# A change to a kernel

A Trainium2 kernel in Tile for eight cores. Each change is traced through the code before it is run; then its result is given, and at the end why.

## The inputs

From the reference program:

~~~python
kernel_name = 'mk_prb_d1_jaxref_r4_dbcecd'
_drawn_inputs = setup_float32
def setup_float32(seed: int=0):
    np.random.seed(seed)
    _w = jnp.asarray
    def _L0_attn_setup():
        import jax, jax.numpy as jnp
        import numpy as np
        B, L, D_IN, D_OUT, H, WIN = (1, 512, 256, 256, 16, 64)
        D_H = D_OUT // H
        key = jax.random.key(0)
        ks = jax.random.split(key, 5)
        s = 0.02
        return {'x': jax.random.normal(ks[0], (B, L, D_IN), dtype=jnp.float32), 'Wq': jax.random.normal(ks[1], (D_IN, D_OUT), dtype=jnp.float32) * s, 'Wk': jax.random.normal(ks[2], (D_IN, D_OUT), dtype=jnp.float32) * s, 'Wv': jax.random.normal(ks[3], (D_IN, D_OUT), dtype=jnp.float32) * s, 'Wo': jax.random.normal(ks[4], (D_OUT, D_IN), dtype=jnp.float32) * s}
    _L0_attn_in = _L0_attn_setup()
    def _L0_ffn_setup():
        import jax, jax.numpy as jnp
        import numpy as np
        EPS = 1e-06
        LN_EPS = 1e-05
        def _absmean_core(W):
            gamma = jnp.mean(jnp.abs(W)) + EPS
            Ws = W / gamma
            Wq = jnp.sign(Ws) * jnp.minimum(jnp.round(jnp.abs(Ws)), 1.0)
            return (Wq, gamma)
        @jax.custom_vjp
        def absmean(W):
            return _absmean_core(W)[0]
        def _absmean_fwd(W):
            Wq, gamma = _absmean_core(W)
            return (Wq, gamma)
        def _absmean_bwd(gamma, g):
            return (g / gamma,)
        absmean.defvjp(_absmean_fwd, _absmean_bwd)
        def layernorm(x, w, b, eps=LN_EPS):
            mu = jnp.mean(x, axis=-1, keepdims=True)
            var = jnp.mean((x - mu) ** 2, axis=-1, keepdims=True)
            return (x - mu) * jax.lax.rsqrt(var + eps) * w + b
        key = jax.random.key(0)
        k1, k2, k3 = jax.random.split(key, 3)
        d, h = (256, 1024)
        B, T = (8, 512)
        return {'x': jax.random.normal(k1, (B, T, d), jnp.float32), 'W_fc': jax.random.normal(k2, (h, d), jnp.float32), 'ln_w': jnp.ones((h,), jnp.float32), 'ln_b': jnp.zeros((h,), jnp.float32), 'W_proj': jax.random.normal(k3, (d, h), jnp.float32)}
    _L0_ffn_in = _L0_ffn_setup()
    _d = {'L0_attn_x': _L0_attn_in['x'], 'L0_attn_Wq': _L0_attn_in['Wq'], 'L0_attn_Wk': _L0_attn_in['Wk'], 'L0_attn_Wv': _L0_attn_in['Wv'], 'L0_attn_Wo': _L0_attn_in['Wo'], 'L0_ffn_W_fc': _L0_ffn_in['W_fc'], 'L0_ffn_ln_w': _L0_ffn_in['ln_w'], 'L0_ffn_ln_b': _L0_ffn_in['ln_b'], 'L0_ffn_W_proj': _L0_ffn_in['W_proj']}
    _x0 = _d['L0_attn_x']
    _d['L0_attn_x'] = jax.random.normal(jax.random.fold_in(jax.random.key(0), 1), (8, 512, 256), dtype=_x0.dtype)
    del _x0
    return _d
def setup_float32(seed=0):
    import zlib
    import numpy as np
    out = dict(_drawn_inputs(seed))
    spreads = {'L0_ffn_ln_w': (1.0, 0.2), 'L0_ffn_ln_b': (0.0, 0.1)}
    factors = {'L0_attn_Wq': 8.0, 'L0_attn_Wk': 8.0, 'L0_attn_Wv': 8.0, 'L0_attn_Wo': 8.0}
    for name, (base, spread) in spreads.items():
        noise = np.random.default_rng([zlib.crc32(name.encode()), seed]).standard_normal(out[name].shape)
        drawn = base * np.exp(spread * noise) if base else spread * noise
        out[name] = jnp.asarray(drawn.astype(out[name].dtype))
    for name, factor in factors.items():
        out[name] = (out[name] * factor).astype(out[name].dtype)
    return out
def setup_inputs():
    return {k: jnp.asarray(v).astype(jnp.bfloat16) for k, v in setup_float32(0).items()}
~~~

## The kernel

This version passes the check below.

~~~python
import concourse.bass as bass
import concourse.tile as tile
from concourse import mybir
from concourse.libnrt import (
    PhysicalAddress,
    get_dma_mask_from_physical,
    logical_to_physical_core_id,
)
FP32 = mybir.dt.float32
BF16 = mybir.dt.bfloat16
ALU = mybir.AluOpType
ACTF = mybir.ActivationFunctionType
ENG = mybir.EngineType
ALL8 = ("core_a", "core_b", "hbm")
CHIP = [list(range(8))]
def input_shard_spec():
    return {
        "L0_attn_x": (ALL8, None, None),
        "L0_ffn_W_fc": (ALL8, None),
        "L0_ffn_W_proj": (None, ALL8),
        "L0_ffn_ln_w": (ALL8,),
        "L0_ffn_ln_b": (ALL8,),
    }
def _root_of(arm):
    r = arm.logical % 8
    return logical_to_physical_core_id(arm.logical - r, arm.node_id_4, trn_type="TRN2")
def kernel(tc, ins, outs):
    nc = tc.nc
    out = outs[0]
    x = ins["L0_attn_x"]
    with (
        tc.sbuf_pool(name="const", bufs=1) as cp,
        tc.sbuf_pool(name="big", bufs=1) as bp,
        tc.sbuf_pool(name="work", bufs=4) as wp,
        tc.psum_pool(name="psc", bufs=2) as psc,
        tc.psum_pool(name="pmm", bufs=2) as pmm,
        tc.psum_pool(name="ppc", bufs=2) as ppc,
        tc.manual_schedule(engines={ENG.PE, ENG.Activation, ENG.DVE, ENG.Pool, ENG.SP}),
    ):
        x_sb = bp.tile([128, 4, 256], BF16, name="x_sb")
        xv = x[0].rearrange("(t p) d -> p t d", p=128)
        wfc = bp.tile([128, 256], BF16, name="wfc")
        wpj = bp.tile([128, 2, 128], BF16, name="wpj")
        W = {n: bp.tile([128, 2, 256], BF16, name=n) for n in ("Wq", "Wk", "Wv", "Wo")}
        lnb = cp.tile([128, 128], BF16, name="lnb")
        lnwb = cp.tile([128, 128], BF16, name="lnwb")
        lnw = cp.tile([128, 1], BF16, name="lnw")
        def load_w(e, n):
            e.dma_start(out=W[n][:], in_=ins["L0_attn_" + n][:, :].rearrange("(c p) n -> p c n", p=128))
        def load_x(e, t):
            e.dma_start(out=x_sb[:, t], in_=xv[:, t])
        load_x(nc.sync, 0)
        load_x(nc.sync, 1)
        load_x(nc.scalar, 2)
        load_x(nc.scalar, 3)
        nc.sync.dma_start(out=wfc[:], in_=ins["L0_ffn_W_fc"][:, :])
        nc.scalar.dma_start(out=wpj[:], in_=ins["L0_ffn_W_proj"][:, :].rearrange("(c p) h -> p c h", p=128))
        load_w(nc.sync, "Wq")
        load_w(nc.scalar, "Wk")
        load_w(nc.sync, "Wv")
        nc.sync.dma_start(out=lnb[:], in_=ins["L0_ffn_ln_b"][:].unsqueeze(0).to_broadcast([128, 128]))
        nc.sync.dma_start(out=lnwb[:], in_=ins["L0_ffn_ln_w"][:].unsqueeze(0).to_broadcast([128, 128]))
        nc.sync.dma_start(out=lnw[:], in_=ins["L0_ffn_ln_w"][:].unsqueeze(1))
        load_w(nc.sync, "Wo")
        wz = cp.tile([128, 512], BF16, name="wz")
        nc.vector.memset(wz[:], 0.0)
        ones = cp.tile([128, 128], BF16, name="ones")
        nc.vector.memset(ones[:], 1.0)
        zm = cp.tile([128, 128], BF16, name="zm")
        nc.vector.memset(zm[:], 0.0)
        hm_a = cp.tile([128, 2, 4], FP32, name="hm_a")
        nc.vector.memset(hm_a[:], 0.25)
        onesf = cp.tile([128, 128], FP32, name="onesf")
        nc.vector.memset(onesf[:], 1.0)
        eps5 = cp.tile([128, 1], FP32, name="eps5")
        nc.vector.memset(eps5[:], 1e-5)
        shift = cp.tile([128, 1], FP32, name="shift")
        nc.vector.memset(shift[:], -20.0)
        xnT = bp.tile([128, 2, 512], BF16, name="xnT")
        kT = bp.tile([128, 2, 576], BF16, name="kT")
        nc.vector.memset(kT[:, :, 0:64], 0.0)
        vt = bp.tile([128, 4, 2, 16, 17], BF16, name="vt")
        nc.vector.memset(vt[:, :, 1, :, 16:17], 1.0)
        nc.vector.memset(vt[64:128, 0, 0], 0.0)
        MW = 520
        mine = bp.tile([128, MW], BF16, name="mine")
        nc.vector.memset(mine[:, 512:MW], 1.0)
        tot1 = bp.tile([128, 2], FP32, name="tot1")
        tot8 = bp.tile([128, 8, 2], FP32, name="tot8")
        every = bp.tile([128, 8, MW], BF16, name="every")
        res = [bp.tile([128, 256], BF16, name=f"res{t}") for t in range(4)]
        recv = [bp.tile([128, 8, 256], BF16, name=f"recv{t}") for t in range(4)]
        mhalf = cp.tile([128, 4], FP32, name="mhalf")
        nc.gpsimd.memset(mhalf[:], -0.5)
        ident = cp.tile([128, 128], BF16, name="ident")
        nc.gpsimd.affine_select(out=ident[:], in_=ones[:], pattern=[[-1, 128]], compare_op=ALU.is_equal,
                                fill=0.0, base=0, channel_multiplier=1)
        hm_b = cp.tile([128, 2, 4], FP32, name="hm_b")
        nc.gpsimd.affine_select(out=hm_b[:], in_=hm_a[:], pattern=[[-64, 2], [-16, 4]], compare_op=ALU.is_ge,
                                fill=0.0, base=0, channel_multiplier=1)
        hm_c = cp.tile([128, 2, 4], FP32, name="hm_c")
        nc.gpsimd.affine_select(out=hm_c[:], in_=hm_b[:], pattern=[[64, 2], [16, 4]], compare_op=ALU.is_ge,
                                fill=0.0, base=15, channel_multiplier=-1)
        mk3 = cp.tile([128, 3, 64], BF16, name="mk3")
        for r in range(2):
            p = slice(64 * r, 64 * r + 64)
            nc.gpsimd.affine_select(out=mk3[p, 0], in_=zm[p, 0:64], pattern=[[1, 64]], compare_op=ALU.is_ge,
                                    fill=-1e30, base=-1, channel_multiplier=-1)
            nc.gpsimd.affine_select(out=mk3[p, 1], in_=zm[p, 0:64], pattern=[[-1, 64]], compare_op=ALU.is_ge,
                                    fill=-1e30, base=0, channel_multiplier=1)
        mkA = mk3[:, 1:3].rearrange("p a j -> p (a j)")
        mkB = mk3[:, 0:2].rearrange("p a j -> p (a j)")
        with tc.collective(replica_groups=CHIP, shared_outs=[tot8[:], every[:]] + [r_[:] for r_ in recv], sems=6) as cc:
            junkp = psc.tile([128, 2, 512], FP32, name="junkp", tag="sc")
            for k in range(9):
                nc.tensor.matmul(junkp[:, k % 2], ones[:], wz[:], start=True, stop=True)
            st = wp.tile([128, 4, 6], FP32, name="st")
            mv = wp.tile([128, 4, 2], FP32, name="mv")
            rs = wp.tile([128, 4], FP32, name="rs")
            ve = wp.tile([128, 4], FP32, name="ve")
            xn = bp.tile([128, 4, 256], BF16, name="xn")
            hm = cp.tile([128, 4], FP32, name="hm")
            id2 = cp.tile([128, 64], BF16, name="id2")
            asum = wp.tile([128, 2], FP32, name="asum")
            junk = wp.tile([128, 256], BF16, name="junk")
            junk2 = wp.tile([128, 256], BF16, name="junk2")
            def bn(t):
                nc.vector.bn_stats(st[:, t], x_sb[:, t])
            def ag(t):
                nc.vector.bn_aggr(mv[:, t], st[:, t])
            def rstd(t):
                nc.vector.tensor_scalar(ve[:, t:t + 1], mv[:, t, 1:2], 1e-5, None, ALU.add)
                nc.gpsimd.tensor_tensor(rs[:, t:t + 1], ve[:, t:t + 1], mhalf[:, 0:1], ALU.pow)
            def norm_x(t, pool, tag):
                nc.vector.tensor_scalar(xn[:, t], x_sb[:, t], mv[:, t, 0:1], rs[:, t:t + 1], ALU.subtract, ALU.mult)
                pxt = pool.tile([128, 2, 128], BF16, name="pxt", tag=tag)
                for c in range(2):
                    nc.tensor.transpose(pxt[:, c], xn[:, t, c * 128:(c + 1) * 128], ident[:])
                nc.scalar.copy(xnT[:, :, 128 * t:128 * t + 128], pxt[:])
            nc.scalar.activation(junk[:], wfc[:], ACTF.Abs, accum_out=asum[:, 0:1])
            nc.scalar.activation(junk2[:], wpj[:].rearrange("p c h -> p (c h)"), ACTF.Abs, accum_out=asum[:, 1:2])
            bn(0)
            bn(1)
            ag(0)
            nc.vector.tensor_tensor(hm[:], hm_c[:, 0], hm_c[:, 1], ALU.add)
            rstd(0)
            ag(1)
            nc.vector.tensor_tensor(id2[:], ident[:, 0:64], ident[:, 64:128], ALU.add)
            rstd(1)
            bn(2)
            bn(3)
            ag(2)
            norm_x(0, pmm, "mm")
            rstd(2)
            ag(3)
            nc.gpsimd.tensor_copy(mk3[:, 2], mk3[:, 0])
            norm_x(1, pmm, "mm")
            rstd(3)
            ptot = psc.tile([128, 2], FP32, name="ptot", tag="sc")
            nc.tensor.matmul(ptot[:], onesf[:], asum[:], start=True, stop=True)
            nc.vector.tensor_copy(tot1[:], ptot[:])
            inc = cc.remote_dma_broadcast_einops(tot8[:], tot1[:], remote_sem=cc.sems[0], repeat="R p f -> S p R f")
            cc.wait_inc(cc.sems[0], inc, acquire=[tot8[:]])
            qm = bp.tile([128, 2, 8, 4, 64], BF16, name="qm")
            qT = bp.tile([128, 2, 512], BF16, name="qT")
            def proj_mm(g, hf, pool, tag):
                pq = pool.tile([128, 2, 256], FP32, name="pq", tag=tag)
                for a, w in enumerate(("Wq", "Wk")):
                    for c in range(2):
                        nc.tensor.matmul(pq[:, a], W[w][:, c, g * 128:(g + 1) * 128],
                                         xnT[:, c, 256 * hf:256 * hf + 256], start=c == 0, stop=c == 1)
                return pq
            def q_evac(pq, g, hf):
                nc.scalar.copy(qT[:, g, 256 * hf:256 * hf + 256], pq[:, 0])
            def k_evac(pq, g, hf):
                nc.scalar.copy(kT[:, g, 64 + 256 * hf:320 + 256 * hf], pq[:, 1])
            def q_mask(g, hf, i, eng):
                eng.tensor_scalar(qm[:, g, 4 * hf:4 * hf + 4, i, :],
                                  qT[:, g, 256 * hf:256 * hf + 256].rearrange("p (b q) -> p b q", q=64),
                                  hm[:, i:i + 1], None, ALU.mult)
            def v_mm(t):
                pv = pmm.tile([128, 256], FP32, name="pv", tag="mm")
                for c in range(2):
                    nc.tensor.matmul(pv[:], xnT[:, c, 128 * t:128 * t + 128], W["Wv"][:, c, :], start=c == 0, stop=c == 1)
                return pv
            def v_evac(pv, t):
                nc.scalar.copy(vt[:, t, 1, :, 0:16], pv[:].rearrange("p (h d) -> p h d", d=16))
                nc.gpsimd.tensor_copy(vt[0:64, t, 0], vt[0:64, t, 1])
                if t < 3:
                    nc.gpsimd.tensor_copy(vt[64:128, t + 1, 0], vt[64:128, t, 1])
            def scores(n):
                t, g = divmod(n, 2)
                ps = psc.tile([128, 2, 512], FP32, name="ps", tag="sc")
                rhs = [id2[64 * r:64 * r + 64, :].unsqueeze(1).to_broadcast([64, 4, 64]) for r in range(2)]
                rows = [slice(0, 64), slice(64, 128)]
                for bb, mk in enumerate((mkA, mkB)):
                    for r in range(2):
                        nc.tensor.matmul(ps[:, r, 256 * bb:256 * bb + 256], mk[rows[r]], rhs[r],
                                         start=bb == 0, stop=False, tile_position=(64 * r, 0))
                q = [[qm[rows[r], g, 2 * t + bb].rearrange("p i q -> p (i q)") for r in range(2)] for bb in range(2)]
                o = 64 * (2 * t + 1)
                for half, off in ((0, o), (1, o - 64)):
                    for r in range(2):
                        nc.tensor.matmul(ps[rows[half], r, 0:256], kT[rows[r], g, off:off + 64], q[0][r],
                                         start=False, stop=False, tile_position=(64 * r, 64 * half))
                for r in range(2):
                    nc.tensor.matmul(ps[:, r, 256:512], kT[rows[r], g, o:o + 128], q[1][r],
                                     start=False, stop=True, tile_position=(64 * r, 0))
                return ps
            def expo(ps):
                pr = wp.tile([128, 2, 2, 4, 64], BF16, name="pr")
                nc.scalar.activation(pr[:].rearrange("p r b i q -> p (r b i q)"), ps[:].rearrange("p r n -> p (r n)"),
                                     ACTF.Exp, bias=shift[:])
                return pr
            pcs_ = {}
            def pvmm(n, pr):
                t, g = divmod(n, 2)
                if g == 0:
                    pcs_[t] = ppc.tile([128, 2, 8, 17], FP32, name="pc", tag="pc")
                pc = pcs_[t]
                for h in range(8):
                    for bb in range(2):
                        nc.tensor.matmul(pc[64 * bb:64 * bb + 64, g, h, :], pr[:, h // 4, bb, h % 4, :],
                                         vt[:, t, bb, g * 8 + h, :], start=True, stop=True, tile_position=(0, 64 * bb))
            cxs = {}
            cT = bp.tile([128, 4, 2, 128], BF16, name="cT")
            base = bp.tile([128, 4, 256], FP32, name="base")
            rd = bp.tile([128, 4, 2, 8], FP32, name="rd")
            def norm(t):
                pc = pcs_[t]
                cx = wp.tile([128, 2, 8, 16], BF16, name="cx")
                nc.vector.reciprocal(rd[:, t], pc[:, :, :, 16])
                nc.vector.tensor_tensor(cx[:], pc[:, :, :, 0:16], rd[:, t].unsqueeze(3).to_broadcast([128, 2, 8, 16]), ALU.mult)
                cxs[t] = cx
            def ctr(t):
                pt = pmm.tile([128, 2, 128], BF16, name="pt", tag="mm")
                for g in range(2):
                    nc.tensor.transpose(pt[:, g], cxs[t][:, g].rearrange("p h d -> p (h d)"), ident[:])
                nc.vector.tensor_copy(cT[:, t], pt[:])
            def wo(t):
                po = pmm.tile([128, 256], FP32, name="po", tag="mm")
                for c in range(2):
                    nc.tensor.matmul(po[:], cT[:, t, c], W["Wo"][:, c, :], start=c == 0, stop=c == 1)
                nc.vector.tensor_tensor(base[:, t], po[:], x_sb[:, t], ALU.add)
            pr = {}
            pq00 = proj_mm(0, 0, ppc, "pc")
            q_evac(pq00, 0, 0)
            k_evac(pq00, 0, 0)
            for i in range(4):
                q_mask(0, 0, i, nc.vector)
            norm_x(2, psc, "sc")
            pq10 = proj_mm(1, 0, ppc, "pc")
            q_evac(pq10, 1, 0)
            norm_x(3, psc, "sc")
            k_evac(pq10, 1, 0)
            for i in range(4):
                q_mask(1, 0, i, nc.vector)
            pv0 = v_mm(0)
            v_evac(pv0, 0)
            ps = scores(0)
            pr[0] = expo(ps)
            pv1 = v_mm(1)
            v_evac(pv1, 1)
            ps = scores(1)
            pr[1] = expo(ps)
            pq01 = proj_mm(0, 1, pmm, "mm")
            q_evac(pq01, 0, 1)
            pq11 = proj_mm(1, 1, pmm, "mm")
            q_evac(pq11, 1, 1)
            th = wp.tile([128, 2], FP32, name="th")
            nth = wp.tile([128, 2], FP32, name="nth")
            nc.vector.tensor_reduce(th[:], tot8[:].rearrange("p r f -> p f r"), mybir.AxisListType.X, ALU.add)
            nc.vector.tensor_scalar(nth[:], th[:], -0.5 / 262144.0, -0.5e-6, ALU.mult, ALU.add)
            nc.vector.tensor_scalar(th[:], th[:], 0.5 / 262144.0, 0.5e-6, ALU.mult, ALU.add)
            tern = []
            for i, w in enumerate((wfc[:], wpj[:].rearrange("p c h -> p (c h)"))):
                tb = wp.tile([128, 256], BF16, name="tb")
                tt = bp.tile([128, 256], BF16, name=f"tern{i}")
                nc.vector.tensor_scalar(tb[:], w, nth[:, i:i + 1], None, ALU.is_lt)
                nc.vector.scalar_tensor_tensor(tt[:], w, th[:, i:i + 1], tb[:], ALU.is_gt, ALU.subtract)
                tern.append(tt)
            ps = scores(2)
            pr[2] = expo(ps)
            k_evac(pq01, 0, 1)
            k_evac(pq11, 1, 1)
            pvmm(0, pr[0])
            for i in range(4):
                nc.vector.tensor_scalar(qm[:, :, 4:8, i, :], qT[:, :, 256:512].rearrange("p g (b q) -> p g b q", q=64),
                                        hm[:, i:i + 1], None, ALU.mult)
            pv2 = v_mm(2)
            v_evac(pv2, 2)
            ps = scores(3)
            pr[3] = expo(ps)
            pvmm(1, pr[1])
            bpart = wp.tile([128, 4], FP32, name="bpart")
            for k in range(4):
                jk = wp.tile([128, 128], BF16, name="jk")
                nc.vector.scalar_tensor_tensor(jk[:], tern[1][:, (k % 2) * 128:(k % 2 + 1) * 128], 1.0,
                                               (lnb if k < 2 else lnwb)[:], ALU.mult, ALU.mult, accum_out=bpart[:, k:k + 1])
            pw = pmm.tile([128, 4, 128], BF16, name="pw", tag="mm")
            for i in range(2):
                for c in range(2):
                    nc.tensor.transpose(pw[:, 2 * i + c], tern[i][:, c * 128:(c + 1) * 128], ident[:])
            nc.vector.tensor_copy(mine[:, 513:517], bpart[:])
            nc.vector.tensor_copy(mine[:, 0:256], pw[:, 0:2].rearrange("p a b -> p (a b)"))
            nc.vector.tensor_tensor(mine[:, 517:519], bpart[:, 2:4], mine[:, 515:517], ALU.subtract)
            nc.vector.tensor_scalar(mine[:, 256:512], pw[:, 2:4].rearrange("p a b -> p (a b)"), lnw[:, 0:1], None, ALU.mult)
            inc = cc.remote_dma_broadcast_einops(every[:], mine[:], remote_sem=cc.sems[1], repeat="R p f -> S p R f")
            cc.wait_inc(cc.sems[1], inc, acquire=[every[:]])
            norm(0)
            pv3 = v_mm(3)
            v_evac(pv3, 3)
            ps = scores(4)
            pr[4] = expo(ps)
            pvmm(2, pr[2])
            ctr(0)
            ps = scores(5)
            pr[5] = expo(ps)
            pvmm(3, pr[3])
            norm(1)
            wo(0)
            ps = scores(6)
            pr[6] = expo(ps)
            pvmm(4, pr[4])
            ctr(1)
            ps = scores(7)
            pr[7] = expo(ps)
            pvmm(5, pr[5])
            norm(2)
            wo(1)
            def ffn1(t):
                ph = psc.tile([128, 8, 128], FP32, name="ph", tag="sc")
                for j in range(8):
                    for c in range(2):
                        nc.tensor.matmul(ph[:, j], every[:, j, c * 128:(c + 1) * 128], xnT[:, c, 128 * t:128 * t + 128],
                                         start=c == 0, stop=c == 1)
                return ph
            def gelu(ph):
                gT = wp.tile([128, 8, 128], BF16, name="gT")
                nc.scalar.activation(gT[:].rearrange("p j n -> p (j n)"), ph[:].rearrange("p j n -> p (j n)"), ACTF.Gelu)
                return gT
            def sq(gT):
                g2 = wp.tile([128, 8, 128], BF16, name="g2")
                nc.vector.tensor_tensor(g2[:], gT[:], gT[:], ALU.mult)
                return g2
            bsum = wp.tile([128, 6], FP32, name="bsum")
            csc = wp.tile([128, 2], FP32, name="csc")
            b16 = wp.tile([128, 6], BF16, name="b16")
            pb = pmm.tile([128, 2, 256], FP32, name="pb", tag="mm")
            bc = bp.tile([128, 2, 256], FP32, name="bc")
            ph = ffn1(0)
            nc.vector.tensor_reduce(bsum[:], every[:, :, 513:519].rearrange("p r f -> p f r"), mybir.AxisListType.X, ALU.add)
            nc.vector.tensor_copy(b16[:, 0:2], bsum[:, 0:2])
            nc.vector.tensor_tensor(csc[:], bsum[:, 2:4], bsum[:, 4:6], ALU.add)
            nc.vector.tensor_copy(b16[:, 2:4], csc[:])
            nc.vector.tensor_tensor(b16[:, 4:6], csc[:], b16[:, 2:4], ALU.subtract)
            for c in range(2):
                nc.tensor.matmul(pb[:, 0, c * 128:(c + 1) * 128], b16[:, c:c + 1].to_broadcast([128, 128]), ident[:],
                                 start=True, stop=True)
            for c in range(2):
                for k in range(2):
                    nc.tensor.matmul(pb[:, 1, c * 128:(c + 1) * 128], b16[:, 2 + 2 * k + c:3 + 2 * k + c].to_broadcast([128, 128]),
                                     ident[:], start=k == 0, stop=k == 1)
            pvmm(6, pr[6])
            ctr(2)
            nc.scalar.copy(bc[:], pb[:])
            gT = {}
            g2 = {}
            gT[0] = gelu(ph)
            pvmm(7, pr[7])
            ph = ffn1(1)
            gT[1] = gelu(ph)
            wo(2)
            norm(3)
            ctr(3)
            base2 = {}
            def addbias(t):
                base2[t] = bp.tile([128, 256], FP32, name=f"base2_{t}")
                nc.gpsimd.tensor_tensor(base2[t][:], base[:, t], bc[:, 0], ALU.add)
            for t in range(3):
                addbias(t)
            def ffn2(gT, g2, first):
                pg = pmm.tile([128, 258], FP32, name="pg", tag="mm")
                if first:
                    for k, g_ in enumerate((gT, g2)):
                        for j in range(8):
                            nc.tensor.matmul(pg[:, 256 + k:257 + k], g_[:, j], ones[:, 0:1], start=j == 0, stop=j == 7)
                n = 256 if first else 257
                for j in range(8):
                    nc.tensor.matmul(pg[:, 0:n], gT[:, j], every[:, j, 256:256 + n], start=j == 0, stop=j == 7)
                if not first:
                    for j in range(8):
                        nc.tensor.matmul(pg[:, 257:258], g2[:, j], ones[:, 0:1], start=j == 0, stop=j == 7)
                return pg
            def stats(t, pg):
                nmu = wp.tile([128, 1], FP32, name="nmu")
                nc.vector.tensor_scalar(nmu[:], pg[:, 256:257], -1.0 / 1024, None, ALU.mult)
                m2 = wp.tile([128, 1], FP32, name="m2")
                nc.vector.scalar_tensor_tensor(m2[:], nmu[:], nmu[:], eps5[:], ALU.mult, ALU.subtract)
                va = wp.tile([128, 1], FP32, name="va")
                nc.vector.scalar_tensor_tensor(va[:], pg[:, 257:258], 1.0 / 1024, m2[:], ALU.mult, ALU.subtract)
                nc.vector.tensor_scalar(va[:], va[:], 1e-5, None, ALU.max)
                rr = wp.tile([128, 1], FP32, name="rr")
                nc.gpsimd.tensor_tensor(rr[:], va[:], mhalf[:, 0:1], ALU.pow)
                return nmu, rr
            def fin(t, pg, nmu, rr):
                nr = wp.tile([128, 1], FP32, name="nr")
                nc.vector.tensor_tensor(nr[:], nmu[:], rr[:], ALU.mult)
                u = wp.tile([128, 256], FP32, name="u")
                nc.vector.scalar_tensor_tensor(u[:], bc[:, 1], nr[:], base2[t][:], ALU.mult, ALU.add)
                nc.vector.scalar_tensor_tensor(res[t][:], pg[:, 0:256], rr[:], u[:], ALU.mult, ALU.add)
            def send(t):
                sem = cc.sems[2 + t]
                for arm in tc.SwitchCoreId([ENG.Pool, ENG.SP], n=256):
                    r = arm.logical % 8
                    root = _root_of(arm)
                    if r:
                        pa_ = PhysicalAddress.from_phys(root, node_id=arm.node_id_4)
                        mask = get_dma_mask_from_physical(int(arm) % 128, root)
                        cc.remote_dma(recv[t][:, r], res[t][:], remote_sem=sem, pid=pa_.pnc,
                                      routing_id=pa_.rid, dma_engine_mask=mask)
                    else:
                        tot = 0
                        for k in range(1, 8):
                            ph_ = logical_to_physical_core_id(arm.logical + k, arm.node_id_4, trn_type="TRN2")
                            tot += bin(get_dma_mask_from_physical(ph_, root)).count("1")
                        cc.wait_inc(sem, tot, acquire=[recv[t][:]])
                        tok = slice(t * 128, (t + 1) * 128)
                        nc.sync.dma_start(out=out[0, tok, :], in_=res[t][:])
                        nc.sync.dma_start(out=out[1:8, tok, :].rearrange("r p d -> p r d"), in_=recv[t][:, 1:8])
            g2[0] = sq(gT[0])
            pg0 = ffn2(gT[0], g2[0], False)
            wo(3)
            ph = ffn1(2)
            gT[2] = gelu(ph)
            g2[1] = sq(gT[1])
            s0 = stats(0, pg0)
            pg1 = ffn2(gT[1], g2[1], False)
            fin(0, pg0, *s0)
            send(0)
            ph = ffn1(3)
            gT[3] = gelu(ph)
            g2[2] = sq(gT[2])
            s1 = stats(1, pg1)
            addbias(3)
            pg2 = ffn2(gT[2], g2[2], False)
            fin(1, pg1, *s1)
            send(1)
            g2[3] = sq(gT[3])
            s2 = stats(2, pg2)
            pg3 = ffn2(gT[3], g2[3], True)
            fin(2, pg2, *s2)
            send(2)
            s3 = stats(3, pg3)
            fin(3, pg3, *s3)
            send(3)
~~~

## The check

Each version is built for the chip and then run in the instruction-level simulator with its race detector on. The run must end, and the outputs must be finite and agree with the reference within bounds. A version can fail by a data race, a semaphore race, a deadlock, NaN or inf, wrong values, a read of memory that it has not written, or a refusal by the build. The simulator fills memory that was never written with NaN and refuses most reads of bytes that still belong to an earlier tile. Tile gives a tile its slot at its first write; tiles of one tag take their slots in the order in which the code first writes them, while other ready work may be reordered; a deadlock over slots is found when the kernel is built. The race detector takes semaphore waits and drains, with what follows from them, as order. Queue order serves between TensorE's matmuls and transposes, except in the row-tile case below; on another engine it does not order a compute instruction's write after an earlier compute instruction's read, whatever the distance. It also counts as data races, when nothing orders them, two engines on one PSUM bank and 32-partition quadrant, reads included; two matmuls from different row tiles of one tiling mode into one bank and quadrant; and two Pool instructions in which different Q7 cores both read or both write the same 16 partitions, the cores being counted from each operand's start partition. A wait on an engine's compute instruction covers its earlier compute instructions. Most reads of SBUF or PSUM bytes last written under another tensor's name are refused, padding included.

## Change 1, to the kernel above

~~~diff
--- before.py
+++ after.py
@@ -34,7 +34,7 @@
         tc.sbuf_pool(name="work", bufs=4) as wp,
         tc.psum_pool(name="psc", bufs=2) as psc,
         tc.psum_pool(name="pmm", bufs=2) as pmm,
-        tc.psum_pool(name="ppc", bufs=2) as ppc,
+        tc.psum_pool(name="ppc", bufs=1) as ppc,
         tc.manual_schedule(engines={ENG.PE, ENG.Activation, ENG.DVE, ENG.Pool, ENG.SP}),
     ):
         x_sb = bp.tile([128, 4, 256], BF16, name="x_sb")
@@ -42,46 +42,37 @@
         wfc = bp.tile([128, 256], BF16, name="wfc")
         wpj = bp.tile([128, 2, 128], BF16, name="wpj")
         W = {n: bp.tile([128, 2, 256], BF16, name=n) for n in ("Wq", "Wk", "Wv", "Wo")}
-        lnb = cp.tile([128, 128], BF16, name="lnb")
-        lnwb = cp.tile([128, 128], BF16, name="lnwb")
-        lnw = cp.tile([128, 1], BF16, name="lnw")
+        lw2 = cp.tile([128, 2], BF16, name="lw2")
         def load_w(e, n):
             e.dma_start(out=W[n][:], in_=ins["L0_attn_" + n][:, :].rearrange("(c p) n -> p c n", p=128))
-        def load_x(e, t):
-            e.dma_start(out=x_sb[:, t], in_=xv[:, t])
-        load_x(nc.sync, 0)
-        load_x(nc.sync, 1)
-        load_x(nc.scalar, 2)
-        load_x(nc.scalar, 3)
+        nc.sync.dma_start(out=x_sb[:, 0:2], in_=xv[:, 0:2])
+        nc.scalar.dma_start(out=x_sb[:, 2:4], in_=xv[:, 2:4])
         nc.sync.dma_start(out=wfc[:], in_=ins["L0_ffn_W_fc"][:, :])
         nc.scalar.dma_start(out=wpj[:], in_=ins["L0_ffn_W_proj"][:, :].rearrange("(c p) h -> p c h", p=128))
         load_w(nc.sync, "Wq")
-        load_w(nc.scalar, "Wk")
+        load_w(nc.sync, "Wk")
         load_w(nc.sync, "Wv")
-        nc.sync.dma_start(out=lnb[:], in_=ins["L0_ffn_ln_b"][:].unsqueeze(0).to_broadcast([128, 128]))
-        nc.sync.dma_start(out=lnwb[:], in_=ins["L0_ffn_ln_w"][:].unsqueeze(0).to_broadcast([128, 128]))
-        nc.sync.dma_start(out=lnw[:], in_=ins["L0_ffn_ln_w"][:].unsqueeze(1))
+        nc.sync.dma_start(out=lw2[:, 0:1], in_=ins["L0_ffn_ln_w"][:].unsqueeze(1))
+        nc.sync.dma_start(out=lw2[:, 1:2], in_=ins["L0_ffn_ln_b"][:].unsqueeze(1))
         load_w(nc.sync, "Wo")
         wz = cp.tile([128, 512], BF16, name="wz")
         nc.vector.memset(wz[:], 0.0)
         ones = cp.tile([128, 128], BF16, name="ones")
         nc.vector.memset(ones[:], 1.0)
         zm = cp.tile([128, 128], BF16, name="zm")
-        nc.vector.memset(zm[:], 0.0)
+        nc.vector.memset(zm[:], -20.0)
         hm_a = cp.tile([128, 2, 4], FP32, name="hm_a")
         nc.vector.memset(hm_a[:], 0.25)
         onesf = cp.tile([128, 128], FP32, name="onesf")
         nc.vector.memset(onesf[:], 1.0)
         eps5 = cp.tile([128, 1], FP32, name="eps5")
         nc.vector.memset(eps5[:], 1e-5)
-        shift = cp.tile([128, 1], FP32, name="shift")
-        nc.vector.memset(shift[:], -20.0)
         xnT = bp.tile([128, 2, 512], BF16, name="xnT")
         kT = bp.tile([128, 2, 576], BF16, name="kT")
         nc.vector.memset(kT[:, :, 0:64], 0.0)
-        vt = bp.tile([128, 4, 2, 16, 17], BF16, name="vt")
-        nc.vector.memset(vt[:, :, 1, :, 16:17], 1.0)
-        nc.vector.memset(vt[64:128, 0, 0], 0.0)
+        vt = bp.tile([128, 4, 16, 2, 17], BF16, name="vt")
+        nc.vector.memset(vt[:, :, :, 1, 16:17], 1.0)
+        nc.vector.memset(vt[64:128, 0, :, 0, :], 0.0)
         MW = 520
         mine = bp.tile([128, MW], BF16, name="mine")
         nc.vector.memset(mine[:, 512:MW], 1.0)
@@ -142,95 +133,107 @@
             bn(0)
             bn(1)
             ag(0)
-            nc.vector.tensor_tensor(hm[:], hm_c[:, 0], hm_c[:, 1], ALU.add)
+            ag(1)
             rstd(0)
-            ag(1)
-            nc.vector.tensor_tensor(id2[:], ident[:, 0:64], ident[:, 64:128], ALU.add)
             rstd(1)
             bn(2)
+            nc.vector.tensor_tensor(hm[:], hm_c[:, 0], hm_c[:, 1], ALU.add)
+            norm_x(0, pmm, "mm")
             bn(3)
             ag(2)
-            norm_x(0, pmm, "mm")
+            ag(3)
             rstd(2)
-            ag(3)
-            nc.gpsimd.tensor_copy(mk3[:, 2], mk3[:, 0])
             norm_x(1, pmm, "mm")
             rstd(3)
+            nc.gpsimd.tensor_copy(mk3[:, 2], mk3[:, 0])
             ptot = psc.tile([128, 2], FP32, name="ptot", tag="sc")
             nc.tensor.matmul(ptot[:], onesf[:], asum[:], start=True, stop=True)
             nc.vector.tensor_copy(tot1[:], ptot[:])
             inc = cc.remote_dma_broadcast_einops(tot8[:], tot1[:], remote_sem=cc.sems[0], repeat="R p f -> S p R f")
             cc.wait_inc(cc.sems[0], inc, acquire=[tot8[:]])
+            nc.vector.tensor_tensor(id2[:], ident[:, 0:64], ident[:, 64:128], ALU.add)
             qm = bp.tile([128, 2, 8, 4, 64], BF16, name="qm")
             qT = bp.tile([128, 2, 512], BF16, name="qT")
-            def proj_mm(g, hf, pool, tag):
-                pq = pool.tile([128, 2, 256], FP32, name="pq", tag=tag)
+            def proj_mm(pq, g, hf):
                 for a, w in enumerate(("Wq", "Wk")):
                     for c in range(2):
                         nc.tensor.matmul(pq[:, a], W[w][:, c, g * 128:(g + 1) * 128],
                                          xnT[:, c, 256 * hf:256 * hf + 256], start=c == 0, stop=c == 1)
-                return pq
             def q_evac(pq, g, hf):
                 nc.scalar.copy(qT[:, g, 256 * hf:256 * hf + 256], pq[:, 0])
-            def k_evac(pq, g, hf):
-                nc.scalar.copy(kT[:, g, 64 + 256 * hf:320 + 256 * hf], pq[:, 1])
-            def q_mask(g, hf, i, eng):
-                eng.tensor_scalar(qm[:, g, 4 * hf:4 * hf + 4, i, :],
-                                  qT[:, g, 256 * hf:256 * hf + 256].rearrange("p (b q) -> p b q", q=64),
-                                  hm[:, i:i + 1], None, ALU.mult)
+            def k_evac(pq, g, hf, eng=nc.scalar):
+                o = kT[:, g, 64 + 256 * hf:320 + 256 * hf]
+                if eng is nc.scalar:
+                    eng.copy(o, pq[:, 1])
+                else:
+                    eng.tensor_copy(o, pq[:, 1])
+            def q_mask(g, hf, i):
+                nc.vector.tensor_scalar(qm[:, g, 4 * hf:4 * hf + 4, i, :],
+                                        qT[:, g, 256 * hf:256 * hf + 256].rearrange("p (b q) -> p b q", q=64),
+                                        hm[:, i:i + 1], None, ALU.mult)
+            def q_mask_psum(pq, g, hf, i, eng):
+                o = qm[:, g, 4 * hf:4 * hf + 4, i, :]
+                iv = pq[:, 0].rearrange("p (b q) -> p b q", q=64)
+                if eng is nc.scalar:
+                    eng.mul(o, iv, hm[:, i:i + 1])
+                else:
+                    eng.tensor_scalar(o, iv, hm[:, i:i + 1], None, ALU.mult)
             def v_mm(t):
                 pv = pmm.tile([128, 256], FP32, name="pv", tag="mm")
                 for c in range(2):
                     nc.tensor.matmul(pv[:], xnT[:, c, 128 * t:128 * t + 128], W["Wv"][:, c, :], start=c == 0, stop=c == 1)
                 return pv
             def v_evac(pv, t):
-                nc.scalar.copy(vt[:, t, 1, :, 0:16], pv[:].rearrange("p (h d) -> p h d", d=16))
-                nc.gpsimd.tensor_copy(vt[0:64, t, 0], vt[0:64, t, 1])
+                nc.scalar.copy(vt[:, t, :, 1, 0:16], pv[:].rearrange("p (h d) -> p h d", d=16))
+                nc.gpsimd.tensor_copy(vt[0:64, t, :, 0, :], vt[0:64, t, :, 1, :])
                 if t < 3:
-                    nc.gpsimd.tensor_copy(vt[64:128, t + 1, 0], vt[64:128, t, 1])
+                    nc.gpsimd.tensor_copy(vt[64:128, t + 1, :, 0, :], vt[64:128, t, :, 1, :])
             def scores(n):
                 t, g = divmod(n, 2)
                 ps = psc.tile([128, 2, 512], FP32, name="ps", tag="sc")
-                rhs = [id2[64 * r:64 * r + 64, :].unsqueeze(1).to_broadcast([64, 4, 64]) for r in range(2)]
                 rows = [slice(0, 64), slice(64, 128)]
                 for bb, mk in enumerate((mkA, mkB)):
                     for r in range(2):
-                        nc.tensor.matmul(ps[:, r, 256 * bb:256 * bb + 256], mk[rows[r]], rhs[r],
+                        nc.tensor.matmul(ps[:, r, 256 * bb:256 * bb + 256], mk[rows[r]],
+                                         id2[rows[r], :].unsqueeze(1).to_broadcast([64, 4, 64]),
                                          start=bb == 0, stop=False, tile_position=(64 * r, 0))
-                q = [[qm[rows[r], g, 2 * t + bb].rearrange("p i q -> p (i q)") for r in range(2)] for bb in range(2)]
                 o = 64 * (2 * t + 1)
-                for half, off in ((0, o), (1, o - 64)):
+                for bb in range(2):
                     for r in range(2):
-                        nc.tensor.matmul(ps[rows[half], r, 0:256], kT[rows[r], g, off:off + 64], q[0][r],
-                                         start=False, stop=False, tile_position=(64 * r, 64 * half))
-                for r in range(2):
-                    nc.tensor.matmul(ps[:, r, 256:512], kT[rows[r], g, o:o + 128], q[1][r],
-                                     start=False, stop=True, tile_position=(64 * r, 0))
+                        if bb:
+                            k = kT[rows[r], g, o:o + 128]
+                        else:
+                            own = kT[rows[r], g, o:o + 64]
+                            k = bass.AP(own.tensor, own.offset, [own.ap[0], (-64, 2), own.ap[1]])
+                        nc.tensor.matmul(ps[:, r, 256 * bb:256 * bb + 256], k,
+                                         qm[rows[r], g, 2 * t + bb].rearrange("p i q -> p (i q)"),
+                                         start=False, stop=bb == 1, tile_position=(64 * r, 0))
                 return ps
             def expo(ps):
                 pr = wp.tile([128, 2, 2, 4, 64], BF16, name="pr")
                 nc.scalar.activation(pr[:].rearrange("p r b i q -> p (r b i q)"), ps[:].rearrange("p r n -> p (r n)"),
-                                     ACTF.Exp, bias=shift[:])
+                                     ACTF.Exp)
                 return pr
             pcs_ = {}
             def pvmm(n, pr):
                 t, g = divmod(n, 2)
                 if g == 0:
-                    pcs_[t] = ppc.tile([128, 2, 8, 17], FP32, name="pc", tag="pc")
+                    pcs_[t] = ppc.tile([128, 2, 512], FP32, name="pc", tag="pc")
                 pc = pcs_[t]
                 for h in range(8):
-                    for bb in range(2):
-                        nc.tensor.matmul(pc[64 * bb:64 * bb + 64, g, h, :], pr[:, h // 4, bb, h % 4, :],
-                                         vt[:, t, bb, g * 8 + h, :], start=True, stop=True, tile_position=(0, 64 * bb))
+                    nc.tensor.matmul(pc[:, g, 34 * h:34 * h + 34], pr[:, h // 4, :, h % 4, :],
+                                     vt[:, t, g * 8 + h].rearrange("p b d -> p (b d)"), start=True, stop=True)
             cxs = {}
             cT = bp.tile([128, 4, 2, 128], BF16, name="cT")
             base = bp.tile([128, 4, 256], FP32, name="base")
             rd = bp.tile([128, 4, 2, 8], FP32, name="rd")
             def norm(t):
-                pc = pcs_[t]
                 cx = wp.tile([128, 2, 8, 16], BF16, name="cx")
-                nc.vector.reciprocal(rd[:, t], pc[:, :, :, 16])
-                nc.vector.tensor_tensor(cx[:], pc[:, :, :, 0:16], rd[:, t].unsqueeze(3).to_broadcast([128, 2, 8, 16]), ALU.mult)
+                for bb in range(2):
+                    p = slice(64 * bb, 64 * bb + 64)
+                    v = pcs_[t][p, :, 0:272].rearrange("p g (h s) -> p g h s", s=34)[:, :, :, 17 * bb:17 * bb + 17]
+                    nc.vector.reciprocal(rd[p, t], v[:, :, :, 16])
+                    nc.vector.tensor_tensor(cx[p], v[:, :, :, 0:16], rd[p, t].unsqueeze(3).to_broadcast([64, 2, 8, 16]), ALU.mult)
                 cxs[t] = cx
             def ctr(t):
                 pt = pmm.tile([128, 2, 128], BF16, name="pt", tag="mm")
@@ -243,89 +246,97 @@
                     nc.tensor.matmul(po[:], cT[:, t, c], W["Wo"][:, c, :], start=c == 0, stop=c == 1)
                 nc.vector.tensor_tensor(base[:, t], po[:], x_sb[:, t], ALU.add)
             pr = {}
-            pq00 = proj_mm(0, 0, ppc, "pc")
-            q_evac(pq00, 0, 0)
-            k_evac(pq00, 0, 0)
+            norm_x(2, psc, "sc")
+            pq0 = ppc.tile([128, 2, 2, 256], FP32, name="pq0", tag="pc")
+            proj_mm(pq0[:, 0], 0, 0)
+            q_mask_psum(pq0[:, 0], 0, 0, 0, nc.scalar)
+            q_mask_psum(pq0[:, 0], 0, 0, 1, nc.scalar)
+            q_mask_psum(pq0[:, 0], 0, 0, 2, nc.vector)
+            q_mask_psum(pq0[:, 0], 0, 0, 3, nc.vector)
+            k_evac(pq0[:, 0], 0, 0)
+            norm_x(3, psc, "sc")
+            proj_mm(pq0[:, 1], 1, 0)
+            q_evac(pq0[:, 1], 1, 0)
+            k_evac(pq0[:, 1], 1, 0, nc.vector)
             for i in range(4):
-                q_mask(0, 0, i, nc.vector)
-            norm_x(2, psc, "sc")
-            pq10 = proj_mm(1, 0, ppc, "pc")
-            q_evac(pq10, 1, 0)
-            norm_x(3, psc, "sc")
-            k_evac(pq10, 1, 0)
-            for i in range(4):
-                q_mask(1, 0, i, nc.vector)
+                q_mask(1, 0, i)
             pv0 = v_mm(0)
-            v_evac(pv0, 0)
             ps = scores(0)
             pr[0] = expo(ps)
+            v_evac(pv0, 0)
             pv1 = v_mm(1)
-            v_evac(pv1, 1)
             ps = scores(1)
             pr[1] = expo(ps)
-            pq01 = proj_mm(0, 1, pmm, "mm")
+            v_evac(pv1, 1)
+            pq01 = pmm.tile([128, 2, 256], FP32, name="pq01", tag="mm")
+            proj_mm(pq01, 0, 1)
             q_evac(pq01, 0, 1)
-            pq11 = proj_mm(1, 1, pmm, "mm")
+            pq11 = pmm.tile([128, 2, 256], FP32, name="pq11", tag="mm")
+            proj_mm(pq11, 1, 1)
             q_evac(pq11, 1, 1)
+            pvmm(0, pr[0])
             th = wp.tile([128, 2], FP32, name="th")
             nth = wp.tile([128, 2], FP32, name="nth")
             nc.vector.tensor_reduce(th[:], tot8[:].rearrange("p r f -> p f r"), mybir.AxisListType.X, ALU.add)
             nc.vector.tensor_scalar(nth[:], th[:], -0.5 / 262144.0, -0.5e-6, ALU.mult, ALU.add)
             nc.vector.tensor_scalar(th[:], th[:], 0.5 / 262144.0, 0.5e-6, ALU.mult, ALU.add)
             tern = []
-            for i, w in enumerate((wfc[:], wpj[:].rearrange("p c h -> p (c h)"))):
+            tbs = []
+            ws = (wfc[:], wpj[:].rearrange("p c h -> p (c h)"))
+            for i in range(2):
                 tb = wp.tile([128, 256], BF16, name="tb")
+                nc.vector.tensor_scalar(tb[:], ws[i], nth[:, i:i + 1], None, ALU.is_lt)
+                tbs.append(tb)
+            for i in range(2):
                 tt = bp.tile([128, 256], BF16, name=f"tern{i}")
-                nc.vector.tensor_scalar(tb[:], w, nth[:, i:i + 1], None, ALU.is_lt)
-                nc.vector.scalar_tensor_tensor(tt[:], w, th[:, i:i + 1], tb[:], ALU.is_gt, ALU.subtract)
+                nc.vector.scalar_tensor_tensor(tt[:], ws[i], th[:, i:i + 1], tbs[i][:], ALU.is_gt, ALU.subtract)
                 tern.append(tt)
             ps = scores(2)
             pr[2] = expo(ps)
             k_evac(pq01, 0, 1)
             k_evac(pq11, 1, 1)
-            pvmm(0, pr[0])
+            pvmm(1, pr[1])
             for i in range(4):
                 nc.vector.tensor_scalar(qm[:, :, 4:8, i, :], qT[:, :, 256:512].rearrange("p g (b q) -> p g b q", q=64),
                                         hm[:, i:i + 1], None, ALU.mult)
-            pv2 = v_mm(2)
-            v_evac(pv2, 2)
-            ps = scores(3)
-            pr[3] = expo(ps)
-            pvmm(1, pr[1])
-            bpart = wp.tile([128, 4], FP32, name="bpart")
-            for k in range(4):
-                jk = wp.tile([128, 128], BF16, name="jk")
-                nc.vector.scalar_tensor_tensor(jk[:], tern[1][:, (k % 2) * 128:(k % 2 + 1) * 128], 1.0,
-                                               (lnb if k < 2 else lnwb)[:], ALU.mult, ALU.mult, accum_out=bpart[:, k:k + 1])
             pw = pmm.tile([128, 4, 128], BF16, name="pw", tag="mm")
             for i in range(2):
                 for c in range(2):
                     nc.tensor.transpose(pw[:, 2 * i + c], tern[i][:, c * 128:(c + 1) * 128], ident[:])
-            nc.vector.tensor_copy(mine[:, 513:517], bpart[:])
+            tpT = bp.tile([128, 2, 128], BF16, name="tpT")
+            nc.scalar.copy(tpT[:], pw[:, 2:4])
+            ps = scores(3)
+            pr[3] = expo(ps)
             nc.vector.tensor_copy(mine[:, 0:256], pw[:, 0:2].rearrange("p a b -> p (a b)"))
-            nc.vector.tensor_tensor(mine[:, 517:519], bpart[:, 2:4], mine[:, 515:517], ALU.subtract)
-            nc.vector.tensor_scalar(mine[:, 256:512], pw[:, 2:4].rearrange("p a b -> p (a b)"), lnw[:, 0:1], None, ALU.mult)
+            nc.vector.tensor_scalar(mine[:, 256:512], pw[:, 2:4].rearrange("p a b -> p (a b)"), lw2[:, 0:1], None, ALU.mult)
+            pbp = pmm.tile([128, 2, 2], FP32, name="pbp", tag="mm")
+            for c in range(2):
+                nc.tensor.matmul(pbp[:, :, c], tpT[:, c], lw2[:], start=True, stop=True)
+            nc.vector.tensor_copy(mine[:, 513:517], pbp[:].rearrange("p a c -> p (a c)"))
+            nc.vector.tensor_tensor(mine[:, 517:519], pbp[:, 0], mine[:, 513:515], ALU.subtract)
             inc = cc.remote_dma_broadcast_einops(every[:], mine[:], remote_sem=cc.sems[1], repeat="R p f -> S p R f")
             cc.wait_inc(cc.sems[1], inc, acquire=[every[:]])
             norm(0)
+            pv2 = v_mm(2)
+            v_evac(pv2, 2)
             pv3 = v_mm(3)
             v_evac(pv3, 3)
             ps = scores(4)
             pr[4] = expo(ps)
             pvmm(2, pr[2])
+            pvmm(3, pr[3])
             ctr(0)
             ps = scores(5)
             pr[5] = expo(ps)
-            pvmm(3, pr[3])
             norm(1)
             wo(0)
             ps = scores(6)
             pr[6] = expo(ps)
             pvmm(4, pr[4])
+            pvmm(5, pr[5])
             ctr(1)
             ps = scores(7)
             pr[7] = expo(ps)
-            pvmm(5, pr[5])
             norm(2)
             wo(1)
             def ffn1(t):
@@ -350,8 +361,8 @@
             bc = bp.tile([128, 2, 256], FP32, name="bc")
             ph = ffn1(0)
             nc.vector.tensor_reduce(bsum[:], every[:, :, 513:519].rearrange("p r f -> p f r"), mybir.AxisListType.X, ALU.add)
-            nc.vector.tensor_copy(b16[:, 0:2], bsum[:, 0:2])
-            nc.vector.tensor_tensor(csc[:], bsum[:, 2:4], bsum[:, 4:6], ALU.add)
+            nc.vector.tensor_copy(b16[:, 0:2], bsum[:, 2:4])
+            nc.vector.tensor_tensor(csc[:], bsum[:, 0:2], bsum[:, 4:6], ALU.add)
             nc.vector.tensor_copy(b16[:, 2:4], csc[:])
             nc.vector.tensor_tensor(b16[:, 4:6], csc[:], b16[:, 2:4], ALU.subtract)
             for c in range(2):
@@ -435,11 +446,11 @@
             gT[2] = gelu(ph)
             g2[1] = sq(gT[1])
             s0 = stats(0, pg0)
+            ph = ffn1(3)
+            gT[3] = gelu(ph)
             pg1 = ffn2(gT[1], g2[1], False)
             fin(0, pg0, *s0)
             send(0)
-            ph = ffn1(3)
-            gT[3] = gelu(ph)
             g2[2] = sq(gT[2])
             s1 = stats(1, pg1)
             addbias(3)
~~~

### Trace

1. The hunks, in order.
 - `ppc` goes from `bufs=2` to `bufs=1`.
 - `lnb`, `lnwb` and `lnw` become `lw2` [128,2]. The x loads merge in pairs, and Wk moves to the sync queue.
 - `zm` holds -20 instead of 0, and `shift` is gone. `vt` becomes [128,4,16,2,17].
 - The normalisation prologue is reordered, so `hm`, `id2` and the `mk3[:, 2]` copy move.
 - `proj_mm` takes its destination. `q_mask_psum` is new, and `k_evac` may run on VectorE.
 - `scores` uses one matmul per (bb, r), with a hand-built key pattern. `expo` has no bias.
 - `pvmm` is one matmul per head into `pc` [128,2,512]. `norm` works by 64-partition halves.
 - `pq0` is one two-bank tile. `v_evac`, `pvmm` and `v_mm` calls move.
 - The bias sums go through `tpT` and `pbp`, and the columns of `bsum` are renumbered.
 - `ffn1(3)` and its gelu move ahead of `ffn2(1)`.

2. PSUM space. `psc` takes 2 slots of 2 banks, 4 in all. `pmm` takes 2 slots of 1 bank. `ppc` takes 1 slot of `[128, 2, 512]` FP32, which is 4096 B or 2 banks. The sum is 8 banks, exactly the number the Trainium skill gives per partition. `pq0` is 2·2·256·4 = 4096 B and fits the same slot.

3. Can one `ppc` slot deadlock? First writes run `pq0`, `pc0`, `pc1`, `pc2`, `pc3`.
 - `pvmm(0)` comes after every reader of `pq0` (masks, `q_evac`, both `k_evac`).
 - `pvmm(2)` follows `norm(0)`, `pvmm(4)` follows `norm(1)`, and `pvmm(6)` follows `norm(2)`.
 - `norm(0)` waits only on `pvmm(0)` and `pvmm(1)`, and on VectorE work whose TensorE inputs (`pw`, `pbp`) are issued before `pvmm(2)`. There is no cycle.

4. `pmm` slots. The order is pxt0, pxt1, pv0, pv1, pq01, pq11, pw, pbp, pv2, pv3, pt, po and so on.
 - pq01 needs pv0 free; `v_evac(pv0, 0)` follows `expo` of 0, issued earlier.
 - pw needs `k_evac(pq01, 0, 1)`, and pbp needs `k_evac(pq11, 1, 1)`; both precede.
 - pv2 needs pw's three readers, and pv3 needs pbp's two VectorE readers; all precede.
 - At the tail the allocation order pg0, po, pg1, pg2, pg3 is unchanged.

5. `psc` and `pr`. The `sc` order is junkp, ptot, pxt2, pxt3, ps0. pxt3 needs `tot1` copied, which is issued earlier. `pr` has four slots: pr[4] needs `pvmm(0)`, and pr[7] needs `pvmm(3)`, now earlier. ph3 needs `gelu` of 1, which has been issued.

6. Is the -20 still applied once everywhere? `mk3` keeps `zm` where allowed and fills -1e30 elsewhere. `id2` has a single 1 per row at p mod 64, so the mask matmul adds -20 or -1e30 to each score. -20 is exact in bf16, and 0·(-1e30) is 0. `zm` has no other reader. The exponent's input equals the old one.

7. The key pattern. `[own.ap[0], (-64, 2), own.ap[1]]` starting at o yields columns o..o+63, then o-64..o-1.
 - At t=0, o=64 and the second block is columns 0..63, zeroed by the `kT` memset. At t=1 it is 128..191, and at t=3, o=448, it is 384..447. All are inside 576 and on the same partitions.
 - Output partitions 0..63 are the own block and 64..127 the previous one, as the two removed half matmuls gave; `mkA` has the same order.
 - The Trainium skill says later dims are element steps along the partition, so the step is legal there.
 - Could dependency tracking miss the negative reach? Columns 256..319, needed at t=2, were written by the first-half `k_evac`, and `scores(2)` already reads them. How the builder records a hand-built pattern is not printed.

8. Accumulation flags. In bank r, only the bb=0 mask has `start`. It clears the bank's bits, so the bb=1 mask overwrites and the q·k matmuls add. r=0 and r=1 use different banks, so row tiles never share one.

9. `pvmm`. The stationary `pr[:, h // 4, :, h % 4, :]` is [128,2,64], so M=128 with row 64·bb+q. The moving operand is 34 columns (b, d), and the output goes to 34h..34h+33, ending at 272 within 512. Only blocks with b = bb are wanted; `norm` slices `17 * bb:17 * bb + 17` on partitions 64·bb. Each matmul starts and stops alone, so clearing other heads' bits harms nothing. Two-dim stationary patterns are new here, but an operand's pattern has up to four dims.

10. Is every `vt` byte written before `pvmm`? For t=0, partitions 64..127 of b=0 come from the memset, 0..63 from the Pool copy, and b=1 from ScalarE plus the ones column. For t=1, `v_evac(pv0, 0)` and `v_evac(pv1, 1)` fill it. For t=2 and 3, `v_evac(pv2, 2)` and `v_evac(pv3, 3)` precede `pvmm(4)`. The two Pool copies touch disjoint partition halves.

11. `qT[:, 0, 0:256]` is now never written. Its readers are `q_mask(1, 0, i)`, which takes g=1, and the later mask, which takes 256:512. Neither touches it. `qm` for g=0 gets i=0,1 from ScalarE and i=2,3 from VectorE, all four written. `hm` is written before them, and the 0.25 factor is exact.

12. Two engines on one bank. `pq0[:, 0]` is read by ScalarE and VectorE, and so is `pw`. Each pair is within one tensor, where Tile serialises same-bank accesses by different engines. `pq0[:, 1]` lies in the other bank.

13. Bias sums. `pw[:, 2:4]` is [h, d], so `tpT[:, c]` transposed times `lw2` gives Σ_h tern·(ln_w, ln_b) per d. The columns are 513,514 for ln_w, 515,516 for ln_b and 517,518 for the ln_w residual. Then `b16[:, 0:2]` takes `bsum[:, 2:4]`, which is ln_b, and `csc` adds 0:2 and 4:6, which is ln_w. This agrees with `bc[:, 0]` as bias and `bc[:, 1]` as the mean factor. `pbp[:, :, c]` writes two fp32 columns with step 2; the second start clears bits only, not data.

14. Operand legality. `norm` has one PSUM input and one SBUF input on the same half. `eng.mul` with a [128,1] scale is ScalarE's pointer scale. `mine[:, 517:519]` reads `mine[:, 513:515]` just after its write, which Tile orders.

15. Weighing. No slot cycle, unwritten read or index mismatch appears. The riskiest new access is the negative-step stationary read of `kT`; `nc.vector.memset(kT[:, :, 0:64], 0.0)` and the earlier `k_evac` supply its bytes. The residue is builder acceptance of the two-dim stationary patterns. The forecast is a pass.

Verdict before the run: it passes the check (chance of passing: 83 in 100).

### Result

The version was refused by the build.

~~~text
AssertionError: matmul: the stationary operand (lhsT) lowers to [[1152, 64], [-64, 2], [1, 64]], which must be a [K, M] pattern with exactly one free dimension (got 3 dims including the partition dim); slice or rearrange lhsT so its free dims merge (the compiler back end: "RHS AP can only have one free dimension")
~~~

## Trying a fix

The message says that a stationary operand lowers to `[[1152, 64], [-64, 2], [1, 64]]`, and that it may have only one free dimension. 1152 is the `kT` row, 2·576; -64 and 2 come from `bass.AP(own.tensor, own.offset, [own.ap[0], (-64, 2), own.ap[1]])` in `scores` at bb=0. Own and previous block, in that order, cannot merge into one forward run. Swapping them would contradict `mkA` and the partition halves of `vt`, so that one matmul must become two column halves again. `pvmm` repeats the slip: `pr[:, h // 4, :, h % 4, :]` has steps 256 and 1, counts 2 and 64, also unmergeable. A repair must make b and q adjacent in `pr`. Ordering the score columns i, b, q does so, keeping one matmul per head and one flat exponential.

~~~diff
--- before.py
+++ after.py
@@ -191,26 +191,26 @@
             def scores(n):
                 t, g = divmod(n, 2)
-                ps = psc.tile([128, 2, 512], FP32, name="ps", tag="sc")
+                ps = psc.tile([128, 2, 4, 2, 64], FP32, name="ps", tag="sc")
                 rows = [slice(0, 64), slice(64, 128)]
                 for bb, mk in enumerate((mkA, mkB)):
                     for r in range(2):
-                        nc.tensor.matmul(ps[:, r, 256 * bb:256 * bb + 256], mk[rows[r]],
+                        nc.tensor.matmul(ps[:, r, :, bb, :], mk[rows[r]],
                                          id2[rows[r], :].unsqueeze(1).to_broadcast([64, 4, 64]),
                                          start=bb == 0, stop=False, tile_position=(64 * r, 0))
                 o = 64 * (2 * t + 1)
-                for bb in range(2):
+                for half, off in ((0, o), (1, o - 64)):
                     for r in range(2):
-                        if bb:
-                            k = kT[rows[r], g, o:o + 128]
-                        else:
-                            own = kT[rows[r], g, o:o + 64]
-                            k = bass.AP(own.tensor, own.offset, [own.ap[0], (-64, 2), own.ap[1]])
-                        nc.tensor.matmul(ps[:, r, 256 * bb:256 * bb + 256], k,
-                                         qm[rows[r], g, 2 * t + bb].rearrange("p i q -> p (i q)"),
-                                         start=False, stop=bb == 1, tile_position=(64 * r, 0))
+                        nc.tensor.matmul(ps[rows[half], r, :, 0, :], kT[rows[r], g, off:off + 64],
+                                         qm[rows[r], g, 2 * t], start=False, stop=False,
+                                         tile_position=(64 * r, 64 * half))
+                for r in range(2):
+                    nc.tensor.matmul(ps[:, r, :, 1, :], kT[rows[r], g, o:o + 128],
+                                     qm[rows[r], g, 2 * t + 1], start=False, stop=True,
+                                     tile_position=(64 * r, 0))
                 return ps
             def expo(ps):
-                pr = wp.tile([128, 2, 2, 4, 64], BF16, name="pr")
-                nc.scalar.activation(pr[:].rearrange("p r b i q -> p (r b i q)"), ps[:].rearrange("p r n -> p (r n)"),
+                pr = wp.tile([128, 2, 4, 2, 64], BF16, name="pr")
+                nc.scalar.activation(pr[:].rearrange("p r i b q -> p (r i b q)"),
+                                     ps[:].rearrange("p r i b q -> p (r i b q)"),
                                      ACTF.Exp)
                 return pr
@@ -222,5 +222,6 @@
                 pc = pcs_[t]
                 for h in range(8):
-                    nc.tensor.matmul(pc[:, g, 34 * h:34 * h + 34], pr[:, h // 4, :, h % 4, :],
+                    nc.tensor.matmul(pc[:, g, 34 * h:34 * h + 34],
+                                     pr[:, h // 4, h % 4].rearrange("p b q -> p (b q)"),
                                      vt[:, t, g * 8 + h].rearrange("p b d -> p (b d)"), start=True, stop=True)
             cxs = {}
~~~

Every stationary operand now has one free dimension: 64 or 128 adjacent `kT` columns, and 128 adjacent `pr` columns. `ps` still takes two banks, r selects the bank, and each bank still has one clearing matmul before its accumulations. The new risk is the strided PSUM output, four runs of 64 with step 128, whose columns interleave between bb=0 and bb=1. A second refusal or a race hidden by this build error may also show. A pass remains likelier. Chance of passing: 77 in 100.

The patched version passed the check.

The pass confirms both stationary repairs and the strided score output together; no run tested the `pr` layout alone, and the patched version was not run on a chip. The patch cures the fault for the check and gives up the single matmul per r at `bb == 0`. "must become two column halves again" is false: own and previous keys copied adjacently into another tile would also give one free dimension. "A repair must make b and q adjacent in `pr`" is false too: one matmul per head and block, as in the kernel before the change, also has a stationary operand with one free dimension, at the price of the merged matmul.

## Why change 1 failed

The rule comes from the message: in these matmuls, which set no `perf_mode`, a stationary operand is a `[K, M]` pattern with exactly one free dimension. The kernel before the change met it at both places: `scores` used two matmuls of 64 contiguous key columns per row tile, split by `half`, and `pvmm` took `pr[:, h // 4, bb, h % 4, :]`, one block at a time. That the same rule would refuse the merged `pr` slice is likely, but was not run.

On a chip. The build refuses this version, so no program exists and nothing reaches a chip.

The trace in hindsight. Step 7 went wrong. It printed the pattern and concluded that "later dims are element steps along the partition, so the step is legal there". That settles where the bytes lie, not what a stationary operand may look like. Step 9 did the same for `pr`: "an operand's pattern has up to four dims" is the general encoding, not the matmul's rule. Step 15 named "builder acceptance of the two-dim stationary patterns" as the residue and still forecast a pass.

The printed code gave a strong hint. The stationary operands of the passing kernel's attention part have one free dim: `kT[rows[r], g, off:off + 64]`, `cT[:, t, c]`, `pr[:, h // 4, bb, h % 4, :]`, and masks flattened by `rearrange("p a j -> p (a j)")`. The earlier code spent two matmuls on exactly the swapped block order, and the patched version does so again.

Steps 2 and 3, on PSUM space and the single `ppc` slot, hold, and the pass of the patched version agrees with them.

To carry over. When a change gives a stationary operand a new pattern, hand-built or sliced, write out its dims after merging and, unless `perf_mode` is a DoubleRow mode, require one free dimension; the moving operand's multi-dim patterns prove nothing for it.
